# A change to a kernel

A Trainium2 kernel in raw Bass. Each change is traced through the code before it is run; then its result is given, and at the end why.

## The inputs

From the reference program:

~~~python
kernel_name = 'mk_xattn_ffn_d1_seqx_r4_293de5'
~~~

The reference program's inputs, by name, type and shape:

~~~text
x: float32 [2, 512, 512]
ctx_2048: float32 [2, 1024, 512]
L0_xattn_Wq: float32 [512, 512]
L0_xattn_bq: float32 [512]
L0_xattn_Wkv: float32 [512, 1024]
L0_xattn_bkv: float32 [1024]
L0_xattn_Wp: float32 [512, 512]
L0_xattn_bp: float32 [512]
L0_ffn_Wg: float32 [8, 512, 512]
L0_ffn_Wu: float32 [8, 512, 512]
L0_ffn_Wd: float32 [8, 512, 512]
L0_ffn_Wr: float32 [512, 8]
L0_ffn_temperature: float32 [1]
~~~

## The kernel

This version passes the check below. Parts that the changes do not touch are left out, as marked.

~~~python
import concourse.bass as bass
from concourse import mybir
from contextlib import ExitStack
import numpy as np
F32, F16, BF16 = mybir.dt.float32, mybir.dt.float16, mybir.dt.bfloat16
I16, I32 = mybir.dt.int16, mybir.dt.int32
ALU = mybir.AluOpType
ACT = mybir.ActivationFunctionType
AX = mybir.AxisListType
P = 128
T, S, D = 1024, 2048, 512
H, HD = 16, 32
E, F = 8, 512
DK = D // P
QT, KT = T // P, S // P
SG = S // 512
WS = 64.0
PS = 2.0 ** 14
ROUND = 1.5 * 2.0 ** 23
LN255 = float(np.log(255.0))
PASSES = ((0, 0), (0, 1), (1, 0))
LN_EPS = 1e-5
RSQRT_GUESS = 0x5F3759DF
GOLDEN_CENTER = float(1.0 / np.e)
# ... lines 25 to 38 stand in the diff
    out_t = out.rearrange("b (t p) d -> p (b t) d", p=P)
    w_rows = [w.rearrange("e (c p) n -> e p c n", p=P) for w in (A_wg, A_wu, A_wd)]
    ctx = ExitStack()
    with ctx:
        def sb(name, shape, dt=F32):
            return ctx.enter_context(nc.sbuf_tensor(name, shape, dt))
        def sem(name):
            return ctx.enter_context(nc.semaphore(name))
        keys_region = sb("keys_region", [P, H * S // 2])
        query_region = sb("query_region", [P, DK * S])
# ... lines 49 to 65 stand in the diff
        ctx_T = view(work, 4096, 2048, F16, "p (l c k) -> p l c k", l=2, c=DK)
# ... lines 67 to 74 stand in the diff
        wq_hl = view(work, 4096, 2048, F16, "p (l c n) -> p l c n", l=2, c=DK)
# ... lines 76 to 87 stand in the diff
        x_bias = view(work, 9728, 512, F32)
        x1 = view(work, 10240, 512, F32)
        x1_norm = view(work, 10752, 512, F32)
        x1_hl = view(work, 11264, 512, F16, "p (l d) -> p l d", l=2)
        wp_hl = view(work, 12288, 2048, F16, "p (l c n) -> p l c n", l=2, c=DK)
        w_raw = [view(keys_region, 2048 * m, 2048, F32, "p (c n) -> p c n", c=DK) for m in range(3)]
        w_hl = [[view(keys_region, 6144 + 2048 * (3 * e + m), 2048, F16, "p (l c n) -> p l c n", l=2, c=DK)
                 if 3 * e + m < 5 else
                 view(query_region, 0, 2048, F16, "p (l c n) -> p l c n", l=2, c=DK)
                 for m in range(3)] for e in range(2)]
        hid_T = [view(query_region, 2048 + 2048 * c, 2048, F16, "p (l f t) -> p l f t", l=2, f=DK) for c in range(2)]
        tanh_g = [view(work, 512 * s, 512, F32) for s in range(2)]
        gate_1 = [view(work, 1024 + 512 * s, 512, F32) for s in range(2)]
# ... lines 101 to 114 stand in the diff
        ln_a, ln_b = (sb(n, [P, QT]) for n in ("ln_a", "ln_b"))
# ... lines 116 to 129 stand in the diff
        lower_tri = sb("lower_tri", [P, E, E])
        g_sum, g_none, g_has = (sb(n, [P, QT]) for n in ("g_sum", "g_none", "g_has"))
        w_now = sb("w_now", [P, QT, 2])
        psum = ctx.enter_context(nc.psum_tensor("psum", [P, 8, 512], F32))
        def bank(b):
            return psum[:, b, :]
        def bank16(b, dt):
            return psum[:, b, :].bitcast(dt)
        ctx_in, small_in, x_in, wq_in, wp_in = (sem(n) for n in ("ctx_in", "small_in", "x_in", "wq_in", "wp_in"))
        wkv_in = [sem(f"wkv_in{n}") for n in range(2)]
        dve_step, act_step, pool_step = sem("dve_step"), sem("act_step"), sem("pool_step")
        ident_ready = sem("ident_ready")
# ... lines 142 to 146 left out
        k_used = [sem(f"k_used{b}") for b in range(2)]
        k_cut_ready = sem("k_cut_ready")
        kT_full = [sem(f"kT_full{b}") for b in range(2)]
        kT_out = [sem(f"kT_out{b}") for b in range(2)]
        v_full = sem("v_full")
        v_out = [sem(f"v_out{b}") for b in range(2)]
        v_rounded, vT_full, v_ready = sem("v_rounded"), sem("vT_full"), sem("v_ready")
        wq_hi, wq_ready, wp_scaled, wp_hi, wp_ready = (
            sem(n) for n in ("wq_hi", "wq_ready", "wp_scaled", "wp_hi", "wp_ready"))
        x_norm_ready, x_hi, x_cut, xT_full, tokT_ready = (
# ... lines 157 to 167 stand in the diff
        w_hi = [sem(f"w_hi{m}") for m in range(3)]
        w_ready = [sem(f"w_ready{m}") for m in range(3)]
        gate_full, up_full, tanh_ready = sem("gate_full"), sem("up_full"), sem("tanh_ready")
        hidden_ready = [sem(f"hidden_ready{b}") for b in range(2)]
        hid_hi, hid_cut, down_full = sem("hid_hi"), sem("hid_cut"), sem("down_full")
        down_out = [[sem(f"down_out{c}{b}") for b in range(2)] for c in range(2)]
        stored, sp_passed = sem("stored"), sem("sp_passed")
        block = ctx.enter_context(nc.Block())
        @block.sync
        def _(sp):
            def passed():
                sp.sem_inc(sp_passed, 1)
# ... lines 180 to 196 left out
            sp.dma_start(wq_raw, A_wq.rearrange("(c p) n -> p c n", p=P)).then_inc(wq_in, 16)
            sp.dma_start(bq_all, A_bq.partition_broadcast(P)).then_inc(wq_in, 16)
            sp.dma_start(wp_raw, A_wp.rearrange("(c p) n -> p c n", p=P)).then_inc(wp_in, 16)
            def transpose_tile(i, first):
                for h in range(H):
                    u = H * i + h
                    sp.wait_ge(probs_ready, u + 1)
                    passed()
# ... lines 205 to 211 stand in the diff
            sp.wait_ge(scores_full, 4 * H * QT)
            for m in range(3):
                sp.dma_start(w_raw[m], w_rows[m][0]).then_inc(w_in[m], 16)
            with sp.Fori(1, E) as e:
                for m in range(3):
                    sp.wait_ge(w_ready[m], e)
# ... lines 218 to 220 left out
            for t in range(QT):
                c, b = t // 4, t % 2
                sp.wait_ge(down_out[c][b], 2 * (E - 1) + (t % 4) // 2 + 1)
                sp.dma_start(out_t[:, t, :], resid[:, t, :]).then_inc(stored, 16)
# ... lines 225 to 242 stand in the diff
        def _(act):
            for n in range(2):
                act.wait_ge(wkv_in[n], 16)
# ... lines 246 to 251 stand in the diff
                for c in (1, 3):
                    act.wait_ge(ctxT_full, 4 * g + c + 1)
                    nc.scalar.activation(ctx_T[:, :, c, :], bank16(1, F16).rearrange("p (l k) -> p l k", l=2),
                                         ACT.Copy).then_inc(ctxT_out[1], 1)
                for s in range(DK):
                    act.wait_ge(k_full, 4 * g + s + 1)
                    act.wait_ge(k_used[s % 2], 2 * g + s // 2)
                    nc.scalar.activation(k_raw[s % 2], bank(2 + s % 2), ACT.Copy, scale=1.0 / WS).then_inc(k_out[s % 2], 1)
                for s in range(DK):
                    act.wait_ge(v_full, 4 * g + s + 1)
                    nc.scalar.activation(v_T[:, s, bass.ds(g * 512, 512)], bank(4 + s % 2), ACT.Identity,
                                         bias=bv_col[:, s:s + 1], scale=1.0 / WS).then_inc(v_out[s % 2], 1)
# ... lines 264 to 275 stand in the diff
            with act.Fori(0, QT // 2) as i:
                for s in range(2):
                    act.wait_ge(x_norm_ready, 2 * i + s + 1)
# ... lines 279 to 284 left out
            act.wait_ge(wp_scaled, 1)
            nc.scalar.activation(wp_hl[:, 0], wp_raw, ACT.Copy).then_inc(wp_hi, 1)
# ... lines 287 to 324 stand in the diff
            with act.Fori(1, QT) as i:
# ... lines 326 to 332 stand in the diff
            nc.scalar.activation(g_w[:, :, :], g_dist[:, :, :], ACT.Exp, scale=-1.0 / 0.1).then_inc(dist_exp, 1)
            nc.scalar.activation(g_fb[:, :, :], g_dist[:, :, :], ACT.Exp, scale=-1.0 / 0.3).then_inc(dist_exp, 1)
            def cut_weights(e, par):
                for m in range(3):
                    act.wait_ge(w_in[m], 16 * e + 16)
                    nc.scalar.activation(w_hl[par][m][:, 0], w_raw[m], ACT.Copy, scale=WS).then_inc(w_hi[m], 1)
# ... lines 339 to 361 left out
        def _(dve):
            own = Steps(dve, dve_step)
            for n in range(2):
                part = slice(n * D, (n + 1) * D)
# ... lines 366 to 372 left out
            def heads(v):
                return v.rearrange("p (h d) -> p h d", h=H)
            def each(v):
                return v.unsqueeze(2).to_broadcast([P, H, HD])
            key_steps = 9
            head = own.n
            with dve.Fori(0, SG) as g:
                dve.wait_ge(ctx_hi, g + 1)
                nc.vector.tensor_tensor(ctx_hl[:, 1], ctx_raw, ctx_hl[:, 0], ALU.subtract).then_inc(ctx_cut, 1)
                for c in (0, 2):
                    dve.wait_ge(ctxT_full, 4 * g + c + 1)
                    nc.vector.tensor_copy(ctx_T[:, :, c, :], bank16(0, F16).rearrange("p (l k) -> p l k", l=2)
                                          ).then_inc(ctxT_out[0], 1)
# ... lines 386 to 409 stand in the diff
                dve.wait_ge(v_out[b], 2 * SG)
            own.link(nc.vector.tensor_reduce(v_amax[:, :], v_T, AX.X, ALU.max, apply_absolute_value=True))
# ... lines 412 to 416 left out
            dve.wait_ge(dve_step, own.base + own.n)
# ... lines 418 to 425 left out
            def rsqrt_steps(own, n):
                var, half_y = ln_a[:, 0:n], ln_b[:, 0:n]
                y = ln_rstd[:, 0:n]
                own.mark(nc.vector.tensor_copy(ln_mean[:, 0:n], ln_mv[:, 0:n, 0]))
                own.link(nc.vector.tensor_scalar(var, ln_mv[:, 0:n, 1], LN_EPS, None, ALU.add))
                own.link(nc.vector.tensor_scalar(y.bitcast(I32), var.bitcast(I32), 1, None, ALU.logical_shift_right))
                own.link(nc.vector.tensor_scalar(y.bitcast(I32), y.bitcast(I32), -1.0, float(RSQRT_GUESS),
                                                 ALU.mult, ALU.add))
                for _ in range(3):
                    own.link(nc.vector.tensor_tensor(half_y, y, y, ALU.mult))
                    own.link(nc.vector.tensor_tensor(half_y, half_y, var, ALU.mult))
                    own.link(nc.vector.tensor_scalar(half_y, half_y, -0.5, 1.5, ALU.mult, ALU.add))
                    own.link(nc.vector.tensor_tensor(y, y, half_y, ALU.mult))
# ... lines 439 to 445 stand in the diff
            q_scale = float(1.0 / np.sqrt(np.float32(HD)))
            own.link(nc.vector.tensor_scalar(bq_all, bq_all, q_scale, None, ALU.mult))
            dve.wait_ge(v_ready, 4 + 4)
            head = own.base + own.n
            with dve.Fori(0, QT // 2) as i:
                for s in range(2):
                    row = resid[:, bass.ds(2 * i + s, 1), :].rearrange("p a d -> p (a d)")
                    dve.wait_ge(x_cut, 2 * i + s)
                    nc.vector.tensor_scalar(x_norm, row, ln_mean[:, bass.ds(2 * i + s, 1)],
                                            ln_rstd[:, bass.ds(2 * i + s, 1)], ALU.subtract, ALU.mult).then_inc(x_norm_ready, 1)
                    dve.wait_ge(x_hi, 2 * i + s + 1)
                    nc.vector.tensor_tensor(x_hl[s][:, 1, :], x_norm, x_hl[s][:, 0, :], ALU.subtract).then_inc(x_cut, 1)
# ... lines 458 to 460 left out
            dve.wait_ge(dve_step, own.base + own.n)
            dve.sem_inc(wp_scaled, 1)
# ... lines 463 to 561 stand in the diff
            own.link(nc.vector.reciprocal(g_inh[:, :, :], g_inh[:, :, :]))
            own.link(nc.vector.tensor_scalar(g_tmp[:, :, :], g_inh[:, :, :], GOLDEN_CENTER, None, ALU.subtract))
            own.link(nc.vector.tensor_scalar(g_dist[:, :, :], g_tmp[:, :, :], -1.0, None, ALU.mult))
            nc.vector.tensor_tensor(g_dist[:, :, :], g_dist[:, :, :], g_tmp[:, :, :], ALU.max).then_inc(dist_ready, 1)
# ... lines 566 to 633 left out
            base = own.base + own.n
# ... lines 635 to 639 left out
            base += per_pair * (E // 2 - 1)
            expert(E - 2, 0, base, True)
# ... lines 642 to 647 stand in the diff
                    for a, b in passes:
                        ins = nc.tensor.matmul(out, lhs(a, c), rhs(b, c), start=n == 0, stop=n == last)
                        n += 1
                return ins
            pe.wait_ge(ident_ready, 2)
            with pe.Fori(0, SG) as g:
                pe.wait_ge(ctx_cut, g + 1)
                for c in range(DK):
                    pe.wait_ge(ctxT_out[c % 2], 2 * g + c // 2)
                    for part in range(2):
                        for s in range(DK):
                            ins = nc.tensor.transpose(bank16(c % 2, F16)[:, part * 512 + s * P:part * 512 + s * P + P],
# ... lines 660 to 664 left out
                for s in range(DK):
                    pe.wait_ge(k_out[s % 2], 2 * g + s // 2)
                    product(bank(2 + s % 2), lambda a, c: ctx_T[:, a, c, s * P:s * P + P],
                            lambda b, c: wkv_hl[:, b, c, 0:D]).then_inc(k_full, 1)
                for s in range(DK):
                    pe.wait_ge(v_out[s % 2], 2 * g + s // 2)
                    product(bank(4 + s % 2), lambda a, c: wkv_hl[:, a, c, D + s * P:D + s * P + P],
                            lambda b, c: ctx_T[:, b, c, :]).then_inc(v_full, 1)
# ... lines 673 to 681 stand in the diff
                pe.wait_ge(kT_out[b], 4 * SG)
# ... lines 683 to 690 stand in the diff
                for s in range(2):
                    pe.wait_ge(x_cut, 2 * i + s + 1)
                    pe.wait_ge(tokT_ready, 2 * i)
                    for part in range(2):
                        for c in range(DK):
                            ins = nc.tensor.transpose(bank16(s, F16)[:, (part * DK + c) * P:(part * DK + c + 1) * P],
                                                      x_hl[s][:, part, c * P:c * P + P], ident_h[:, :])
                    ins.then_inc(xT_full, 1)
            pe.wait_ge(tokT_ready, QT)
            pe.wait_ge(wq_ready, 1)
            def queries(i, s):
                product(bank(2 + s), lambda a, c: tok_T[:, a, c, bass.ds(i * P, P)],
                        lambda b, c: wq_hl[:, b, c, :]).then_inc(q_full, 1)
# ... lines 704 to 713 stand in the diff
            with pe.Fori(0, QT // 2 - 1) as i:
                for s in range(2):
# ... lines 716 to 722 left out
            def values(i, h):
                pe.wait_ge(probsT_in[h % 4], 64 * i + 16 * (h // 4 + 1))
                for t in range(KT):
                    ins = nc.tensor.matmul(bank(6)[:, h * HD:h * HD + HD], p_T[h % 4][:, t, :],
                                           v_int[:, t, h * HD:h * HD + HD], start=t == 0, stop=t == KT - 1)
                ins.then_inc(pv_done, 1)
            def transpose_rows(src):
                for part in range(2):
                    for c in range(DK):
                        ins = nc.tensor.transpose(bank16(7, F16)[:, (part * DK + c) * P:(part * DK + c + 1) * P],
# ... lines 733 to 768 stand in the diff
                        values(i, h - 3)
                    elif not first:
# ... lines 771 to 775 left out
                attention_tile(i, False)
            for h in range(H - 3, H):
# ... lines 778 to 784 stand in the diff
                    c, f = k // 4, k % 4
                    toks = slice(c * 512, c * 512 + 512)
# ... lines 787 to 790 left out
                    product(bank(k % 2), lambda a, d: gate[:, a, d, cols], lambda b, d: tok_T[:, b, d, toks]).then_inc(gate_full, 1)
# ... lines 792 to 823 left out
~~~

## The check

Each version is built for the chip and then run in the instruction-level simulator with its race detector on. The run must end, and the outputs must be finite and agree with the reference within bounds. A version can fail by a data race, a semaphore race, a deadlock, NaN or inf, wrong values, a read of memory that it has not written, or a refusal by the build. The simulator fills memory that was never written with NaN and refuses most reads of bytes that still belong to an earlier tile.

## Change 1, to the kernel above

~~~diff
--- before.py
+++ after.py
@@ -25,14 +25,16 @@
 GOLDEN_LOWER = float(0.5 - np.log(4.0 / 3.0))
 GOLDEN_UPPER = 0.5
 class Steps:
-    def __init__(self, engine, sem, base=0):
-        self.engine, self.sem, self.base, self.n = engine, sem, base, 0
+    def __init__(self, engine, sem, base=0, passed=None):
+        self.engine, self.sem, self.base, self.n, self.passed = engine, sem, base, 0, passed
     def mark(self, instruction):
         self.n += 1
         instruction.then_inc(self.sem, 1)
     def link(self, instruction):
         self.mark(instruction)
         self.engine.wait_ge(self.sem, self.base + self.n)
+        if self.passed:
+            self.passed()
 def xattn_moe(nc, A_x, A_ctx, A_wq, A_bq, A_wkv, A_bkv, A_wp, A_bp, A_wg, A_wu, A_wd, A_wr, A_temp, out):
     x_t = A_x.rearrange("b (t p) d -> p (b t) d", p=P)
     ctx_g = A_ctx.rearrange("b (g s p) d -> (b g) p s d", p=P, s=DK)
@@ -49,17 +51,17 @@
         token_region = sb("token_region", [P, DK * T])
         work = sb("work", [P, 14400])
         resid = sb("resid", [P, QT, D])
-        v_int = sb("v_int", [P, KT, D], BF16)
+        v_int = sb("v_int", [P, KT, D], F16)
         def view(region, at, words, dt, pattern=None, **dims):
             v = region[:, at:at + words]
             if dt != F32:
                 v = v.bitcast(dt)
             return v.rearrange(pattern, **dims) if pattern else v
-        key_parts = view(keys_region, 0, H * S // 2, BF16, "p (h k) -> p h k", h=H)
+        key_parts = view(keys_region, 0, H * S // 2, F16, "p (h k) -> p h k", h=H)
         v_T = view(query_region, 0, DK * S, F32, "p (m k) -> p m k", m=DK)
-        q_int = view(query_region, 0, H * T // 2, BF16, "p (h q) -> p h q", h=H)
+        q_int = view(query_region, 0, H * T // 2, F16, "p (h q) -> p h q", h=H)
         wkv_raw = view(token_region, 0, DK * 2 * D, F32, "p (c n) -> p c n", c=DK)
-        v_T_int = view(token_region, 0, DK * S // 2, BF16, "p (m k) -> p m k", m=DK)
+        v_T_int = view(token_region, 0, DK * S // 2, F16, "p (m k) -> p m k", m=DK)
         tok_T = view(token_region, 0, DK * T, F16, "p (l c t) -> p l c t", l=2, c=DK)
         ctx_raw = view(work, 0, 2048, F32, "p (s d) -> p s d", s=DK)
         ctx_hl = view(work, 2048, 2048, F16, "p (l s d) -> p l s d", l=2, s=DK)
@@ -67,8 +69,7 @@
         wkv_hl = view(work, 6144, 4096, F16, "p (l c n) -> p l c n", l=2, c=DK)
         k_raw = [view(work, 10240 + 512 * s, 512, F32) for s in range(2)]
         k_work = view(work, 11264, 512, F32)
-        k_rest = view(work, 11776, 512, F32)
-        k_cut = [view(work, 12288 + 768 * s, 768, BF16, "p (h r d) -> p h r d", h=H, r=3) for s in range(2)]
+        k_cut = [view(work, 11776 + 512 * s, 512, F16, "p (h r d) -> p h r d", h=H, r=2) for s in range(2)]
         bk_all = view(work, 13824, 512, F32)
         wq_raw = view(work, 0, 2048, F32, "p (c n) -> p c n", c=DK)
         wp_raw = view(work, 2048, 2048, F32, "p (c n) -> p c n", c=DK)
@@ -76,12 +77,12 @@
         x_norm = view(work, 6144, 512, F32)
         x_hl = [view(work, 6656 + 512 * s, 512, F16, "p (l d) -> p l d", l=2) for s in range(2)]
         q_raw = view(work, 7680, 512, F32)
-        q_cut = [view(work, 8192 + 768 * s, 768, BF16, "p (h r d) -> p h r d", h=H, r=3) for s in range(2)]
+        q_cut = [view(work, 8192 + 512 * s, 512, F16, "p (h r d) -> p h r d", h=H, r=2) for s in range(2)]
         x_T = [view(work, 9728 + 512 * s, 512, F16, "p (l c t) -> p l c t", l=2, c=DK) for s in range(2)]
         bq_all = view(work, 11264, 512, F32)
         p_int = [view(work, 1024 * s, 1024, I16) for s in range(2)]
-        p_bf = [view(work, 2048 + 1024 * s, 1024, BF16) for s in range(2)]
-        p_T = [view(work, 4096 + 1024 * s, 1024, BF16, "p (t q) -> p t q", t=KT) for s in range(4)]
+        p_half = [view(work, 2048 + 1024 * s, 1024, F16) for s in range(2)]
+        p_T = [view(work, 4096 + 1024 * s, 1024, F16, "p (t q) -> p t q", t=KT) for s in range(4)]
         att = view(work, 8192, 512, F32)
         att_hl = view(work, 8704, 512, F16, "p (l d) -> p l d", l=2)
         att_T = view(work, 9216, 512, F16, "p (l c t) -> p l c t", l=2, c=DK)
@@ -101,14 +102,13 @@
         hidden = [view(work, 2048 + 512 * s, 512, F32) for s in range(2)]
         ident_f = sb("ident_f", [P, P])
         ident_h = sb("ident_h", [P, P], F16)
-        ident_b = sb("ident_b", [P, P], BF16)
         bp_all = sb("bp_all", [P, D])
         bv_col = sb("bv_col", [P, DK])
         wr_raw = sb("wr_raw", [P, DK, E])
         wr_hl = sb("wr_hl", [P, 2, DK, E], F16)
         temp = sb("temp", [P, 1])
         r_temp = sb("r_temp", [P, 1])
-        k_amax, k_step, k_rstep = (sb(n, [P, H]) for n in ("k_amax", "k_step", "k_rstep"))
+        k_amax, k_step, k_rstep, k_step_w = (sb(n, [P, H]) for n in ("k_amax", "k_step", "k_rstep", "k_step_w"))
         v_amax, v_step, v_rstep, v_fold = (sb(n, [P, DK]) for n in ("v_amax", "v_step", "v_rstep", "v_fold"))
         ln_stats = sb("ln_stats", [P, QT, 6])
         ln_mv = sb("ln_mv", [P, QT, 2])
@@ -116,14 +116,18 @@
         ln_rstd = sb("ln_rstd", [P, QT])
         ln_mean = sb("ln_mean", [P, QT])
         q_amax, q_rstep = (sb(n, [P, H]) for n in ("q_amax", "q_rstep"))
-        q_step = sb("q_step", [P, QT, H])
-        q_step_now = sb("q_step_now", [P, H])
-        s_max = sb("s_max", [P, 4])
-        s_nmax = sb("s_nmax", [P, 1])
+        q_step = sb("q_step", [P, QT, 2, H])
+        q_step_now = sb("q_step_now", [P, 2, H])
+        ln255 = sb("ln255", [P, 1])
+        s_part = sb("s_part", [P, 3])
+        s_max = sb("s_max", [P, 2])
         exp_bias = sb("exp_bias", [P, 2])
-        p_sum = sb("p_sum", [P, H, 2])
+        p_part = sb("p_part", [P, H, 3])
+        p_sum = sb("p_sum", [P, H])
         p_rsum = sb("p_rsum", [P, H])
-        logits = sb("logits", [P, QT, E])
+        ln1_stats = sb("ln1_stats", [P, 6])
+        ln1_mv = sb("ln1_mv", [P, 2])
+        ln1_var, ln1_y, ln1_t = (sb(n, [P, 1]) for n in ("ln1_var", "ln1_y", "ln1_t"))
         g_inh, g_dist, g_w, g_zone, g_fb, g_tmp, g_rank = (
             sb(n, [P, QT, E]) for n in ("g_inh", "g_dist", "g_w", "g_zone", "g_fb", "g_tmp", "g_rank"))
         g_gt, g_eq = (view(work, 4096 + 512 * n, 512, F32, "p (t a b) -> p t a b", t=QT, a=E) for n in range(2))
@@ -157,11 +161,14 @@
             sem(n) for n in ("x_norm_ready", "x_hi", "x_cut", "xT_full", "tokT_ready"))
         q_full, q_out, q_rounded, q_cut_ready = (sem(n) for n in ("q_full", "q_out", "q_rounded", "q_cut_ready"))
         qT_full, qT_out = sem("qT_full"), sem("qT_out")
-        scores_full, bias_ready, exp_done = sem("scores_full"), sem("bias_ready"), sem("exp_done")
+        scores_full, max_ready, exp_done = sem("scores_full"), sem("max_ready"), sem("exp_done")
         probs_ready, pv_done = sem("probs_ready"), sem("pv_done")
         probsT_in = [sem(f"probsT_in{b}") for b in range(4)]
         att_ready, att_cut, misc_full, misc_out = (sem(n) for n in ("att_ready", "att_cut", "misc_full", "misc_out"))
         att_hi, x1_normed, x1_hi, x1_cut = sem("att_hi"), sem("x1_normed"), sem("x1_hi"), sem("x1_cut")
+        x_bias_ready, x1_stats, pool_passed = sem("x_bias_ready"), sem("x1_stats"), sem("pool_passed")
+        pe_passed = sem("pe_passed")
+        logits_full = sem("logits_full")
         neg_exp, dist_ready, dist_exp = sem("neg_exp"), sem("dist_ready"), sem("dist_exp")
         tri_ready = sem("tri_ready")
         w_in = [sem(f"w_in{m}") for m in range(3)]
@@ -205,7 +212,7 @@
                     if not first or h >= 4:
                         sp.wait_ge(pv_done, u - 3)
                         passed()
-                    sp.dma_start_transpose(p_T[h % 4], p_bf[h % 2]).then_inc(probsT_in[h % 4], 16)
+                    sp.dma_start_transpose(p_T[h % 4], p_half[h % 2]).then_inc(probsT_in[h % 4], 16)
             transpose_tile(0, True)
             with sp.Fori(1, QT) as i:
                 transpose_tile(i, False)
@@ -225,18 +232,40 @@
             sp.wait_ge(stored, 16 * QT)
         @block.gpsimd
         def _(pool):
+            def passed():
+                pool.sem_inc(pool_passed, 1)
             own = Steps(pool, pool_step)
+            norm_steps = 15
+            nc.gpsimd.memset(ln255[:, :], LN255).then_inc(ident_ready, 1)
             own.link(nc.gpsimd.memset(ident_f[:, :], 0.0))
             own.link(nc.gpsimd.affine_select(out=ident_f[:, :], in_=ident_f[:, :], compare_op=ALU.not_equal, fill=1.0,
                                              base=0, pattern=[[-1, P]], channel_multiplier=1))
             nc.gpsimd.tensor_copy(ident_h[:, :], ident_f[:, :]).then_inc(ident_ready, 1)
-            nc.gpsimd.tensor_copy(ident_b[:, :], ident_f[:, :]).then_inc(ident_ready, 1)
             own.link(nc.gpsimd.memset(lower_tri[:, :, :], 1.0))
             nc.gpsimd.affine_select(out=lower_tri[:, :, :], in_=lower_tri[:, :, :], compare_op=ALU.is_gt, fill=0.0,
                                     base=0, pattern=[[1, E], [-1, E]], channel_multiplier=0).then_inc(tri_ready, 1)
+            head = own.n
+            pool.wait_ge(small_in, 80)
+            pool.wait_ge(x_norm_ready, QT)
             with pool.Fori(0, QT) as j:
+                row = resid[:, bass.ds(j, 1), :].rearrange("p a d -> p (a d)")
+                nc.gpsimd.tensor_tensor(x_bias, row, bp_all[:, :], ALU.add).then_inc(x_bias_ready, 1)
                 pool.wait_ge(att_hi, j + 1)
                 nc.gpsimd.tensor_tensor(att_hl[:, 1, :], att, att_hl[:, 0, :], ALU.subtract).then_inc(att_cut, 1)
+                pool.wait_ge(x1_stats, j + 1)
+                passed()
+                own = Steps(pool, pool_step, head + norm_steps * j, passed)
+                var, y, t = ln1_var[:, :], ln1_y[:, :], ln1_t[:, :]
+                own.link(nc.gpsimd.tensor_scalar(var, ln1_mv[:, 1:2], LN_EPS, None, ALU.add))
+                own.link(nc.gpsimd.tensor_scalar(y.bitcast(I32), var.bitcast(I32), -0.5, float(RSQRT_GUESS), ALU.mult, ALU.add))
+                for _ in range(3):
+                    own.link(nc.gpsimd.tensor_tensor(t, y, y, ALU.mult))
+                    own.link(nc.gpsimd.tensor_tensor(t, t, var, ALU.mult))
+                    own.link(nc.gpsimd.tensor_scalar(t, t, -0.5, 1.5, ALU.mult, ALU.add))
+                    own.link(nc.gpsimd.tensor_tensor(y, y, t, ALU.mult))
+                nc.gpsimd.tensor_scalar(x1_norm, x1, ln1_mv[:, 0:1], y, ALU.subtract, ALU.mult).then_inc(x1_normed, 1)
+                own.link(nc.gpsimd.tensor_copy(row, x1))
+                assert own.n == norm_steps
                 pool.wait_ge(x1_hi, j + 1)
                 nc.gpsimd.tensor_tensor(x1_hl[:, 1, :], x1_norm, x1_hl[:, 0, :], ALU.subtract).then_inc(x1_cut, 1)
         @block.scalar
@@ -246,6 +275,7 @@
                 part = slice(n * D, (n + 1) * D)
                 nc.scalar.activation(wkv_hl[:, 0, :, part], wkv_raw[:, :, part], ACT.Copy, scale=WS).then_inc(wkv_hi, 1)
             act.wait_ge(small_in, 80)
+            act.wait_ge(ident_ready, 2)
             with act.Fori(0, SG) as g:
                 act.wait_ge(ctx_in, 16 * g + 16)
                 nc.scalar.activation(ctx_hl[:, 0], ctx_raw, ACT.Copy).then_inc(ctx_hi, 1)
@@ -264,12 +294,12 @@
                     for b in range(2):
                         act.wait_ge(kT_full[s % 2], 4 * g + 2 * (s // 2) + b + 1)
                         nc.scalar.activation(
-                            key_parts[0:96, 8 * b:8 * b + 8, bass.ds(g * 512 + s * P, P)],
-                            bank16(6 + b, BF16)[0:96, :].rearrange("p (h k) -> p h k", h=8),
+                            key_parts[0:64, 8 * b:8 * b + 8, bass.ds(g * 512 + s * P, P)],
+                            bank16(6 + b, F16)[0:64, :].rearrange("p (h k) -> p h k", h=8),
                             ACT.Copy).then_inc(kT_out[b], 1)
             for j in range(1, 8, 2):
                 act.wait_ge(vT_full, j + 1)
-                nc.scalar.activation(v_int[:, 2 * j:2 * j + 2, :], bank16(j, BF16).rearrange("p (t d) -> p t d", t=2),
+                nc.scalar.activation(v_int[:, 2 * j:2 * j + 2, :], bank16(j, F16).rearrange("p (t d) -> p t d", t=2),
                                      ACT.Copy).then_inc(v_ready, 1)
             act.wait_ge(wq_in, 32)
             nc.scalar.activation(wq_hl[:, 0], wq_raw, ACT.Copy, scale=WS).then_inc(wq_hi, 1)
@@ -287,38 +317,39 @@
             with act.Fori(0, QT) as i:
                 for b in range(2):
                     act.wait_ge(qT_full, 2 * i + b + 1)
-                    nc.scalar.activation(q_int[0:96, 8 * b:8 * b + 8, bass.ds(i * P, P)],
-                                         bank16(4 + b, BF16)[0:96, :].rearrange("p (h q) -> p h q", h=8),
+                    nc.scalar.activation(q_int[0:64, 8 * b:8 * b + 8, bass.ds(i * P, P)],
+                                         bank16(4 + b, F16)[0:64, :].rearrange("p (h q) -> p h q", h=8),
                                          ACT.Copy).then_inc(qT_out, 1)
             def misc_copy(j, n, dst, src):
-                act.wait_ge(misc_full, 4 * j + n + 1)
+                act.wait_ge(misc_full, 3 * j + n + 1)
                 nc.scalar.activation(dst, src, ACT.Copy).then_inc(misc_out, 1)
             def after_attention(j, h):
                 if h == 4:
                     act.wait_ge(att_ready, j + 1)
                     nc.scalar.activation(att_hl[:, 0, :], att, ACT.Copy).then_inc(att_hi, 1)
-                if h == 11:
+                if h == 7:
+                    misc_copy(j, 0, att_T, bank16(7, F16).rearrange("p (l c t) -> p l c t", l=2, c=DK))
+                if h == 12:
                     act.wait_ge(x1_normed, j + 1)
                     nc.scalar.activation(x1_hl[:, 0, :], x1_norm, ACT.Copy).then_inc(x1_hi, 1)
-                if h == 6:
-                    misc_copy(j, 0, att_T, bank16(7, F16).rearrange("p (l c t) -> p l c t", l=2, c=DK))
-                if h == 13:
+                if h == 15:
                     misc_copy(j, 2, tok_T[:, :, :, bass.ds(j * P, P)],
                               bank16(7, F16).rearrange("p (l c t) -> p l c t", l=2, c=DK))
-                if h == 15:
-                    misc_copy(j, 3, logits[:, bass.ds(j, 1), :].rearrange("p a e -> p (a e)"), bank(7)[:, 0:E])
             def attention_tile(i, first):
                 for h in range(H):
                     u = H * i + h
-                    act.wait_ge(bias_ready, u + 1)
+                    act.wait_ge(max_ready, u + 1)
+                    nc.scalar.activation(exp_bias[:, h % 2:h % 2 + 1], s_max[:, h % 2:h % 2 + 1], ACT.Identity,
+                                         bias=ln255[:, :], scale=q_step_now[:, 1, h:h + 1]).then_inc(act_step, 1)
+                    act.wait_ge(act_step, u + 1)
                     if not first or h >= 2:
                         act.wait_ge(probs_ready, u - 1)
-                    for half in range(2):
-                        slot = (2 * h + half) % 3
+                    for part, (piece, pieces) in enumerate(((0, 1), (1, 1), (2, 2))):
+                        b = (4 * h + piece) % 6
                         nc.scalar.activation(
-                            p_int[h % 2][:, half * 1024:half * 1024 + 1024].rearrange("p (b k) -> p b k", b=2),
-                            psum[:, 2 * slot:2 * slot + 2, :], ACT.Exp, bias=exp_bias[:, h % 2:h % 2 + 1],
-                            scale=q_step_now[:, h:h + 1], accum_out=p_sum[:, h, half:half + 1]).then_inc(exp_done, 1)
+                            p_int[h % 2][:, piece * 512:(piece + pieces) * 512].rearrange("p (b k) -> p b k", b=pieces),
+                            psum[:, b:b + pieces, :], ACT.Exp, bias=exp_bias[:, h % 2:h % 2 + 1],
+                            scale=q_step_now[:, 0, h:h + 1], accum_out=p_part[:, h, part:part + 1]).then_inc(exp_done, pieces)
                     if not first:
                         after_attention(i - 1, h)
             attention_tile(0, True)
@@ -326,7 +357,6 @@
                 attention_tile(i, False)
             for h in range(H):
                 after_attention(QT - 1, h)
-            flat = "p t e -> p (t e)"
             act.wait_ge(dist_ready, 1)
             nc.scalar.activation(g_inh[:, :, :], g_tmp[:, :, :], ACT.Exp, scale=-1.0).then_inc(neg_exp, 1)
             act.wait_ge(dist_ready, 2)
@@ -386,24 +416,22 @@
                 own = Steps(dve, dve_step, head + key_steps * DK * g)
                 for s in range(DK):
                     dve.wait_ge(k_out[s % 2], 2 * g + s // 2 + 1)
-                    add = nc.vector.tensor_tensor(k_work, k_raw[s % 2], bk_all, ALU.add)
-                    own.link(add)
+                    own.link(nc.vector.tensor_tensor(k_work, k_raw[s % 2], bk_all, ALU.add))
+                    dve.sem_inc(k_used[s % 2], 1)
                     own.link(nc.vector.tensor_reduce(k_amax[:, :], heads(k_work), AX.X, ALU.max,
                                                      apply_absolute_value=True))
                     own.link(nc.vector.tensor_scalar(k_step[:, :], k_amax[:, :], 1.0 / 127.0, 1e-8, ALU.mult, ALU.max))
                     own.link(nc.vector.reciprocal(k_rstep[:, :], k_step[:, :]))
                     own.link(nc.vector.tensor_tensor(heads(k_work), heads(k_work), each(k_rstep[:, :]), ALU.mult))
+                    own.mark(nc.vector.tensor_scalar(k_step_w[:, :], k_step[:, :], WS, None, ALU.mult))
                     own.link(nc.vector.tensor_scalar(k_work, k_work, ROUND, ROUND, ALU.add, ALU.subtract))
-                    own.link(nc.vector.tensor_tensor(heads(k_work), heads(k_work), each(k_step[:, :]), ALU.mult))
+                    own.link(nc.vector.tensor_tensor(heads(k_work), heads(k_work), each(k_step_w[:, :]), ALU.mult))
                     dve.wait_ge(kT_full[s % 2], 4 * g + 2 * (s // 2))
                     cut = k_cut[s % 2]
                     own.link(nc.vector.tensor_copy(cut[:, :, 0, :], heads(k_work)))
-                    sub = nc.vector.tensor_tensor(heads(k_rest), heads(k_work), cut[:, :, 0, :], ALU.subtract)
-                    sub.then_inc(k_used[s % 2], 1)
-                    dve.wait_ge(k_used[s % 2], 2 * g + s // 2 + 1)
-                    own.link(nc.vector.tensor_copy(cut[:, :, 1, :], heads(k_rest)))
-                    nc.vector.tensor_tensor(cut[:, :, 2, :], heads(k_rest), cut[:, :, 1, :], ALU.subtract
+                    nc.vector.tensor_tensor(cut[:, :, 1, :], heads(k_work), cut[:, :, 0, :], ALU.subtract
                                             ).then_inc(k_cut_ready, 1)
+                    dve.wait_ge(k_cut_ready, 4 * g + s + 1)
                 assert own.n == key_steps * DK
             own = Steps(dve, dve_step, head + key_steps * DK * SG)
             for b in range(2):
@@ -439,7 +467,7 @@
             rsqrt_steps(own, QT)
             for j in range(0, 8, 2):
                 dve.wait_ge(vT_full, j + 1)
-                nc.vector.tensor_copy(v_int[:, 2 * j:2 * j + 2, :], bank16(j, BF16).rearrange("p (t d) -> p t d", t=2)
+                nc.vector.tensor_copy(v_int[:, 2 * j:2 * j + 2, :], bank16(j, F16).rearrange("p (t d) -> p t d", t=2)
                                       ).then_inc(v_ready, 1)
             dve.wait_ge(wq_hi, 1)
             nc.vector.scalar_tensor_tensor(wq_hl[:, 1], wq_raw, WS, wq_hl[:, 0], ALU.mult, ALU.subtract).then_inc(wq_ready, 1)
@@ -463,99 +491,86 @@
             dve.wait_ge(wp_hi, 1)
             nc.vector.tensor_tensor(wp_hl[:, 1], wp_raw, wp_hl[:, 0], ALU.subtract).then_inc(wp_ready, 1)
             head = own.base + own.n
-            query_steps = 6
+            query_steps = 7
             with dve.Fori(0, QT // 2) as i:
                 own = Steps(dve, dve_step, head + 2 * query_steps * i)
                 for s in range(2):
-                    step = q_step[:, bass.ds(2 * i + s, 1), :].rearrange("p a h -> p (a h)")
+                    step, minus_step = (q_step[:, bass.ds(2 * i + s, 1), n, :].rearrange("p a h -> p (a h)") for n in range(2))
                     dve.wait_ge(q_full, 2 * i + s + 1)
                     link = nc.vector.scalar_tensor_tensor(q_raw, bank(2 + s), q_scale / WS, bq_all, ALU.mult, ALU.add)
                     own.link(link)
                     dve.sem_inc(q_out, 1)
                     own.link(nc.vector.tensor_reduce(q_amax[:, :], heads(q_raw), AX.X, ALU.max, apply_absolute_value=True))
                     own.link(nc.vector.tensor_scalar(q_amax[:, :], q_amax[:, :], 1.0 / 127.0, 1e-8, ALU.mult, ALU.max))
-                    own.mark(nc.vector.tensor_copy(step, q_amax[:, :]))
+                    own.mark(nc.vector.tensor_scalar(step, q_amax[:, :], 1.0 / WS, None, ALU.mult))
+                    own.mark(nc.vector.tensor_scalar(minus_step, q_amax[:, :], -1.0 / WS, None, ALU.mult))
                     own.link(nc.vector.reciprocal(q_rstep[:, :], q_amax[:, :]))
                     own.link(nc.vector.tensor_tensor(heads(q_raw), heads(q_raw), each(q_rstep[:, :]), ALU.mult))
                     dve.wait_ge(qT_full, 4 * i)
-                    nc.vector.tensor_scalar(q_cut[s], heads(q_raw).unsqueeze(2).to_broadcast([P, H, 3, HD]), ROUND, ROUND,
+                    nc.vector.tensor_scalar(q_cut[s], heads(q_raw).unsqueeze(2).to_broadcast([P, H, 2, HD]), ROUND, ROUND,
                                             ALU.add, ALU.subtract).then_inc(q_cut_ready, 1)
                     dve.wait_ge(q_cut_ready, 2 * i + s + 1)
                 assert own.n == 2 * query_steps
             base = head + query_steps * QT
-            def convert(i, h, first):
-                dve.wait_ge(exp_done, 2 * (H * i + h) + 2)
+            def convert(i, h, own):
+                dve.wait_ge(exp_done, 4 * (H * i + h) + 4)
+                own.mark(nc.vector.tensor_reduce(p_sum[:, h:h + 1], p_part[:, h, :], AX.X, ALU.add))
                 if h >= 2:
                     dve.wait_ge(probsT_in[(h - 2) % 4], 64 * i + 16 * ((h - 2) // 4 + 1))
-                elif not first:
+                else:
                     dve.wait_ge(probsT_in[(h - 2) % 4], 64 * i)
-                nc.vector.tensor_copy(p_bf[h % 2], p_int[h % 2]).then_inc(probs_ready, 1)
+                nc.vector.tensor_copy(p_half[h % 2], p_int[h % 2]).then_inc(probs_ready, 1)
             def after_attention(j, h, own):
+                if h == 2:
+                    own.link(nc.vector.reciprocal(p_rsum[:, :], p_sum[:, :]))
                 if h == 3:
                     dve.wait_ge(pv_done, H * j + H)
                     nc.vector.tensor_tensor(heads(att), heads(bank(6)), each(p_rsum[:, :]), ALU.mult).then_inc(att_ready, 1)
-                if h == 5:
-                    own.mark(nc.vector.tensor_tensor(x_bias, resid[:, bass.ds(j, 1), :].rearrange("p a d -> p (a d)"),
-                                                     bp_all[:, :], ALU.add))
-                if h == 9:
-                    dve.wait_ge(dve_step, own.base + own.n)
-                    dve.wait_ge(misc_full, 4 * j + 2)
+                if h == 11:
+                    dve.wait_ge(x_bias_ready, j + 1)
+                    dve.wait_ge(misc_full, 3 * j + 2)
                     own.link(nc.vector.scalar_tensor_tensor(x1, bank(7), 1.0 / PS, x_bias, ALU.mult, ALU.add))
-                    own.link(nc.vector.bn_stats(ln_stats[:, 0, :], x1))
+                    own.link(nc.vector.bn_stats(ln1_stats[:, :], x1))
                     dve.sem_inc(misc_out, 1)
-                    nc.vector.tensor_copy(resid[:, bass.ds(j, 1), :].rearrange("p a d -> p (a d)"), x1)
-                    own.link(nc.vector.bn_aggr(ln_mv[:, 0, :], ln_stats[:, 0, :]))
-                    rsqrt_steps(own, 1)
-                    nc.vector.tensor_scalar(x1_norm, x1, ln_mean[:, 0:1], ln_rstd[:, 0:1], ALU.subtract, ALU.mult
-                                            ).then_inc(x1_normed, 1)
+                    nc.vector.bn_aggr(ln1_mv[:, :], ln1_stats[:, :]).then_inc(x1_stats, 1)
             def attention_tile(i, base, first):
                 own = Steps(dve, dve_step, base)
                 for h in range(H):
                     u = H * i + h
-                    banks = [2 * ((2 * h + half) % 3) for half in range(2)]
+                    if h >= 2:
+                        convert(i, h - 2, own)
+                    elif not first:
+                        convert(i - 1, H + h - 2, own)
+                    if h in (0, H // 2):
+                        half = slice(h, h + H // 2)
+                        own.mark(nc.vector.tensor_copy(
+                            q_step_now[:, :, half], q_step[:, bass.ds(i, 1), :, half].rearrange("p a n h -> p (a n) h")))
+                    banks = [(4 * h + piece) % 6 for piece in range(4)]
                     dve.wait_ge(scores_full, 4 * u + 2)
-                    nc.vector.tensor_reduce(s_max[:, 0:1], psum[:, banks[0]:banks[0] + 2, :], AX.XY, ALU.max)
-                    for b in range(2):
-                        dve.wait_ge(scores_full, 4 * u + 3 + b)
-                        red = nc.vector.tensor_reduce(s_max[:, 1 + b:2 + b], bank(banks[1] + b), AX.X, ALU.max)
-                    if h:
-                        red.then_inc(dve_step, 1)
-                        own.n += 1
-                        convert(i, h - 1, first)
-                    else:
-                        own.link(red)
-                        if not first:
-                            dve.wait_ge(exp_done, 2 * u)
-                            own.link(nc.vector.tensor_tensor(p_rsum[:, :], p_sum[:, :, 0], p_sum[:, :, 1], ALU.add))
-                            own.mark(nc.vector.reciprocal(p_rsum[:, :], p_rsum[:, :]))
-                        own.link(nc.vector.tensor_copy(q_step_now[:, :], q_step[:, bass.ds(i, 1), :].rearrange("p a h -> p (a h)")))
-                    dve.wait_ge(dve_step, own.base + own.n)
-                    if not first or h:
-                        dve.wait_ge(bias_ready, u)
-                    own.link(nc.vector.tensor_reduce(s_nmax[:, :], s_max[:, 0:3], AX.X, ALU.max, negate=True))
-                    nc.vector.tensor_scalar(exp_bias[:, h % 2:h % 2 + 1], s_nmax[:, :], q_step_now[:, h:h + 1], LN255,
-                                            ALU.mult, ALU.add).then_inc(bias_ready, 1)
-                    if h == 0 and not first:
-                        convert(i - 1, H - 1, False)
+                    nc.vector.tensor_reduce(s_part[:, 0:1], psum[:, banks[0]:banks[0] + 2, :], AX.XY, ALU.max)
+                    for piece in (2, 3):
+                        dve.wait_ge(scores_full, 4 * u + piece + 1)
+                        red = nc.vector.tensor_reduce(s_part[:, piece - 1:piece], bank(banks[piece]), AX.X, ALU.max)
+                    own.link(red)
+                    nc.vector.tensor_reduce(s_max[:, h % 2:h % 2 + 1], s_part[:, :], AX.X, ALU.max).then_inc(max_ready, 1)
                     if not first:
                         after_attention(i - 1, h, own)
                 return own.n
             base += attention_tile(0, base, True)
-            per_tile = 2 * H + 3 + 20
+            per_tile = 2 * H + 2 + 3
             with dve.Fori(1, QT) as i:
                 assert attention_tile(i, base + per_tile * (i - 1), False) == per_tile
             base += per_tile * (QT - 1)
             own = Steps(dve, dve_step, base)
-            dve.wait_ge(exp_done, 2 * H * QT)
-            own.link(nc.vector.tensor_tensor(p_rsum[:, :], p_sum[:, :, 0], p_sum[:, :, 1], ALU.add))
-            own.link(nc.vector.reciprocal(p_rsum[:, :], p_rsum[:, :]))
-            convert(QT - 1, H - 1, False)
+            for h in (H - 2, H - 1):
+                convert(QT - 1, h, own)
+            dve.wait_ge(dve_step, own.base + own.n)
             for h in range(H):
                 after_attention(QT - 1, h, own)
             def tokens(v):
                 return v.unsqueeze(2).to_broadcast([P, QT, E])
-            dve.wait_ge(misc_out, 4 * QT)
-            zs = nc.vector.tensor_scalar(g_tmp[:, :, :], logits[:, :, :], 1.0 / WS, r_temp[:, 0:1], ALU.mult, ALU.mult)
+            dve.wait_ge(logits_full, 1)
+            zs = nc.vector.tensor_scalar(g_tmp[:, :, :], bank(0)[:, 0:QT * E].rearrange("p (t e) -> p t e", t=QT), 1.0 / WS, r_temp[:, 0:1], ALU.mult, ALU.mult)
             zs.then_inc(dist_ready, 1)
             dve.wait_ge(neg_exp, 1)
             own.link(nc.vector.tensor_scalar(g_inh[:, :, :], g_inh[:, :, :], 1.0, None, ALU.add))
@@ -642,6 +657,8 @@
             expert(E - 1, 1, base + 9, False)
         @block.tensor
         def _(pe):
+            def passed():
+                pe.sem_inc(pe_passed, 1)
             def product(out, lhs, rhs, pieces=DK, passes=PASSES):
                 n, last = 0, len(passes) * pieces - 1
                 for c in range(pieces):
@@ -673,9 +690,10 @@
                     pe.wait_ge(k_cut_ready, 4 * g + s + 1)
                     for b in range(2):
                         pe.wait_ge(kT_out[b], 4 * g + s)
+                        passed()
                         for h in range(8):
-                            ins = nc.tensor.transpose(bank16(6 + b, BF16)[0:96, h * P:h * P + P],
-                                                      k_cut[s % 2][:, 8 * b + h].rearrange("p r d -> p (r d)"), ident_b[:, :])
+                            ins = nc.tensor.transpose(bank16(6 + b, F16)[0:64, h * P:h * P + P],
+                                                      k_cut[s % 2][:, 8 * b + h].rearrange("p r d -> p (r d)"), ident_h[:, :])
                         ins.then_inc(kT_full[s % 2], 1)
             pe.wait_ge(v_rounded, 1)
             for b in range(2):
@@ -683,8 +701,8 @@
             for j in range(8):
                 for t in range(2):
                     for m in range(DK):
-                        ins = nc.tensor.transpose(bank16(j, BF16)[:, t * 512 + m * P:t * 512 + m * P + P],
-                                                  v_T_int[:, m, (2 * j + t) * P:(2 * j + t + 1) * P], ident_b[:, :])
+                        ins = nc.tensor.transpose(bank16(j, F16)[:, t * 512 + m * P:t * 512 + m * P + P],
+                                                  v_T_int[:, m, (2 * j + t) * P:(2 * j + t + 1) * P], ident_h[:, :])
                 ins.then_inc(vT_full, 1)
             pe.wait_ge(v_ready, 8)
             with pe.Fori(0, QT // 2) as i:
@@ -704,10 +722,11 @@
             def transpose_queries(i, s):
                 pe.wait_ge(q_cut_ready, i + 1)
                 pe.wait_ge(qT_out, 2 * i)
+                passed()
                 for b in range(2):
                     for h in range(8):
-                        ins = nc.tensor.transpose(bank16(4 + b, BF16)[0:96, h * P:h * P + P],
-                                                  q_cut[s][:, 8 * b + h].rearrange("p r d -> p (r d)"), ident_b[:, :])
+                        ins = nc.tensor.transpose(bank16(4 + b, F16)[0:64, h * P:h * P + P],
+                                                  q_cut[s][:, 8 * b + h].rearrange("p r d -> p (r d)"), ident_h[:, :])
                     ins.then_inc(qT_full, 1)
             queries(0, 0)
             queries(1, 1)
@@ -733,36 +752,35 @@
                                                   src[:, part, c * P:c * P + P], ident_h[:, :])
                 ins.then_inc(misc_full, 1)
             def after_attention(j, h):
-                if h in (6, 8, 13, 15):
-                    pe.wait_ge(misc_out, 4 * j + (6, 8, 13, 15).index(h))
-                if h == 6:
+                if h == 7:
+                    pe.wait_ge(misc_out, 3 * j)
                     pe.wait_ge(att_cut, j + 1)
                     transpose_rows(att_hl)
-                if h == 8:
-                    pe.wait_ge(misc_out, 4 * j + 1)
-                    product(bank(7), lambda a, c: att_T[:, a, c, :], lambda b, c: wp_hl[:, b, c, :]).then_inc(misc_full, 1)
-                if h == 13:
+                if h in (9, 10):
+                    if h == 9:
+                        pe.wait_ge(misc_out, 3 * j + 1)
+                    for n, (c, (a, b)) in enumerate((c, ab) for c in (2 * (h - 9), 2 * (h - 9) + 1) for ab in PASSES):
+                        ins = nc.tensor.matmul(bank(7), att_T[:, a, c, :], wp_hl[:, b, c, :],
+                                               start=h == 9 and n == 0, stop=h == 10 and n == 5)
+                    if h == 10:
+                        ins.then_inc(misc_full, 1)
+                if h == 15:
+                    pe.wait_ge(misc_out, 3 * j + 2)
                     pe.wait_ge(x1_cut, j + 1)
                     transpose_rows(x1_hl)
-                if h == 15:
-                    pe.wait_ge(misc_out, 4 * j + 3)
-                    product(bank(7)[:, 0:E], lambda a, c: tok_T[:, a, c, bass.ds(j * P, P)],
-                            lambda b, c: wr_hl[:, b, c, :]).then_inc(misc_full, 1)
-            last_of_slot = {0: 30, 1: 31, 2: 29}
             def attention_tile(i, first):
                 for h in range(H):
-                    u = H * i + h
-                    for half in range(2):
-                        n = 2 * h + half
-                        slot = n % 3
-                        if n >= 3:
-                            pe.wait_ge(exp_done, 2 * H * i + n - 2)
+                    for piece in range(4):
+                        n = 4 * h + piece
+                        if n >= 6:
+                            pe.wait_ge(exp_done, 4 * H * i + n - 5)
                         elif not first:
-                            pe.wait_ge(exp_done, 2 * H * (i - 1) + last_of_slot[slot] + 1)
-                        for b in range(2):
-                            at = (2 * half + b) * 512
-                            nc.tensor.matmul(bank(2 * slot + b), q_int[0:96, h, bass.ds(i * P, P)],
-                                             key_parts[0:96, h, at:at + 512], start=True, stop=True).then_inc(scores_full, 1)
+                            last = max(m for m in range(4 * H) if m % 6 == n)
+                            pe.wait_ge(exp_done, 4 * H * (i - 1) + last + 1)
+                        passed()
+                        nc.tensor.matmul(bank(n % 6), q_int[0:64, h, bass.ds(i * P, P)],
+                                         key_parts[0:64, h, piece * 512:piece * 512 + 512], start=True, stop=True
+                                         ).then_inc(scores_full, 1)
                     if h >= 3:
                         if h == 3 and not first:
                             pe.wait_ge(att_ready, i)
@@ -778,7 +796,12 @@
                 values(QT - 1, h)
             for h in range(H):
                 after_attention(QT - 1, h)
-            pe.wait_ge(misc_out, 4 * QT)
+            pe.wait_ge(misc_out, 3 * QT)
+            for t in range(QT):
+                ins = product(bank(0)[:, t * E:t * E + E], lambda a, c: tok_T[:, a, c, t * P:t * P + P],
+                              lambda b, c: wr_hl[:, b, c, :])
+            ins.then_inc(logits_full, 1)
+            pe.wait_ge(dist_ready, 1)
             def expert(e, par):
                 gate, up, down = w_hl[par]
                 for k in range(8):
~~~

### Trace

1. Hunks in order.
 - `Steps` gains `passed`.
 - `v_int`, `key_parts`, `q_int`, `v_T_int` and `p_T` turn F16. `k_cut` and `q_cut` go from 3 BF16 parts to 2 F16 parts. `ident_b` goes.
 - New tiles: `k_step_w`, `ln255`, `s_part`, `p_part`, `ln1_*`. `q_step` gains a sign axis, and `p_sum` shrinks to [P, H].
 - Semaphores: `max_ready` replaces `bias_ready`; `x_bias_ready`, `x1_stats`, `logits_full` are new.
 - SP transposes `p_half`.
 - Pool takes over `x_bias`, the LN rsqrt and the resid copy.
 - ACT copies 64 rows, computes `exp_bias`, and runs Exp in pieces of 1, 1 and 2 banks.
 - DVE: new K cut, new Q steps, `convert` delayed by two heads, `p_sum` reduced in `convert`, reciprocal at h == 2.
 - PE: scores per bank modulo 6, projection split over h 9 and 10, logits at the end in bank 0.

2. Precision parts. The K value is multiplied by `k_step_w` = 64·step, and `q_cut` repeats the integer twice, so 2·32 = 64 rows give 64·q·k. The scale is `q_amax/WS`. Integers to 127 and probabilities to 255 are exact in F16. Transposes put F16 into F16 PSUM views of rows 0:64, and both readers take 0:64. The factor 64 cancels.

3. Identity. `ident_ready` gets +1 from `ln255` and +1 from `ident_h`; ACT and PE wait for 2, which needs both. No reader of `ident_b` appears in the new lines.

4. K loop. `own.link(add)` waits before `sem_inc(k_used)`, so `k_raw` has been read. Links and marks: add, reduce, scalar, reciprocal, mult, mark, round, mult, copy = 9 = `key_steps`. The last subtract reads `k_work`, and `wait_ge(k_cut_ready, 4*g + s + 1)` precedes the next add. Closed by that line.

5. Q loop. link, reduce, scalar, two marks, reciprocal and mult make 7 = `query_steps`. Both signs of `q_step` are written for each of 8 tiles.

6. Score banks. Head 0 uses 0..3, head 1 uses 4,5,0,1, head 2 uses 2,3,4,5. The two-bank Exp starts at (4h+2)%6 = 2, 0, 4 and never wraps. Piece n=6 waits `exp_done` ≥ 1, when bank 0 has been read by Exp; that Exp followed `max_ready`, so DVE had finished too. At n=63 the wait is 58, piece 57 done, bank 3. On the next tile, n=0 waits for last=60, i.e. 61 in the tile. Head 15's third Exp adds 2 and reaches 64; a wait of 63 or 64 is met by it. Closed.

7. `exp_bias`: s_max·(−step/64)+ln255. ACT waits `max_ready` u+1, then `act_step` u+1 before the Exps. The slot reused two heads later is guarded by head h−1's `act_step` wait, issued after head h−2's Exps. The copy to `q_step_now` at h 0 and 8 is marked, and `own.link(red)` waits for it before `s_max` is written. The old half's readers finished, because `convert` at heads 0 and 1 waited for the earlier tile's Exps.

8. `s_part`: the `s_max` reduction of head h reads it, and head h+1 rewrites it. Is that ordered? No DVE wait on `max_ready` stands between them. Both are on VectorE; the Trainium skill says ACT and DVE are strict FIFO queues, and its VectorE page says that a next op starts after the pipe drains, or earlier if it is not held, but warns only of same-engine read-after-write. A write behind an earlier read streams later. The old code kept a `bias_ready` wait for its like, so this remains a moderate race risk.

9. Pool LN. Per tile: 1+1+12+1 = 15 links, equal to `norm_steps`. `x1_norm` precedes the linked resid copy. DVE writes the next `x1` after `x_bias_ready` j+1, issued after that link, so `x1` and `ln1_mv` are free. `x_bias` at 9728 lies on the old `wkv_hl` and the `x_T[0]` view; the `x_norm_ready` ≥ 8 wait is past `v_ready`. No use of `x_T` is printed.

10. Misc chain for tile j. PE h=7 waits 3j, ACT h=7 raises 3j+1, PE h=9 waits 3j+1, PE h=10 raises `misc_full` 3j+2, DVE h=11 waits for it and raises `misc_out` 3j+2, PE h=15 waits for that and ACT h=15 raises 3j+3. Pool runs between DVE h=11 and ACT h=12. No cycle appears.

11. Logits. Eight groups in bank 0 at columns 8t, each complete before the next. `start` clears bits, not data (the Trainium skill, PSUM page), so earlier columns stay. `logits_full` rises on the last one.

12. `p_sum`. Who holds it when the reciprocal reads it? In tile i: h=0 runs `convert(i - 1, 14)`, h=1 runs `convert(i - 1, 15)`. Now p_sum[0..15] is all tile i−1. At h=2 the body first runs `if h >= 2: convert(i, h - 2, own)`, i.e. `convert(i, 0)`, whose first instruction is `tensor_reduce(p_sum[:, 0:1], p_part[:, 0, :])`. `p_part[:, 0]` holds tile i's sums by then, since `exp_done` ≥ 4·16i+4 was waited. Only at the end of h=2 comes `after_attention(i - 1, 2, own)` with `reciprocal(p_rsum, p_sum)`.

13. Is it saved anywhere? `p_sum` has one slot per head and no parity. The reciprocal is issued after head 2's `own.link(red)`, so it is fully ordered after the overwrite. At i=1 `p_rsum[0]` is 1/sum of tile 1, while bank 6 columns 0:32 hold head 0 of tile 0. At h=3 `att` multiplies them. The same happens at i=4 (tile 3) and i=7 (tile 6). Tile 7 is drained outside the loop and is right. Count check: 16 + 16 + 2 + 1 + 2 = 37 = `per_tile`, so the assert does not object.

14. Size. The sum is of exp(s − max)·255 for a different token, so head 0 of seven tiles is scaled by a ratio of unrelated row sums. That goes through the projection into `x1`, the LN, the router and the experts. Values stay finite. Averaging over 2048 keys makes attention small, which leaves a little room within bounds, but routing can amplify it.

15. Weighing. The stale-free but wrong denominator of step 12 is certain on every schedule. The `s_part` reuse of step 8 is a possible race report, since no wait orders it. Counts and waits elsewhere close. The forecast is a run that ends with finite, wrong outputs.

Verdict before the run: it gives wrong values (chance of passing: 12 in 100).

### Result

The version was refused by the build.

~~~text
AssertionError: ran out of SBUF while allocating tensor lower_tri (dt.float32[128, 8, 8]); need 256B, have 160B (base=229184, top=229344)
  line 844, in kernel: xattn_moe(nc, *args, out)
  line 134, in xattn_moe: lower_tri = sb("lower_tri", [P, E, E])
  line 46, in sb: return ctx.enter_context(nc.sbuf_tensor(name, shape, dt))
~~~

## Why change 1 failed

Another version passed the same check. Against the failing version (the hunks that bear on the fault; 3 others are left out):

~~~diff
--- before.py
+++ after.py
@@ -49,7 +49,7 @@
         keys_region = sb("keys_region", [P, H * S // 2])
         query_region = sb("query_region", [P, DK * S])
         token_region = sb("token_region", [P, DK * T])
-        work = sb("work", [P, 14400])
+        work = sb("work", [P, 13824])
         resid = sb("resid", [P, QT, D])
         v_int = sb("v_int", [P, KT, D], F16)
         def view(region, at, words, dt, pattern=None, **dims):
@@ -70,7 +70,7 @@
         k_raw = [view(work, 10240 + 512 * s, 512, F32) for s in range(2)]
         k_work = view(work, 11264, 512, F32)
         k_cut = [view(work, 11776 + 512 * s, 512, F16, "p (h r d) -> p h r d", h=H, r=2) for s in range(2)]
-        bk_all = view(work, 13824, 512, F32)
+        bk_all = view(work, 12800, 512, F32)
         wq_raw = view(work, 0, 2048, F32, "p (c n) -> p c n", c=DK)
         wp_raw = view(work, 2048, 2048, F32, "p (c n) -> p c n", c=DK)
         wq_hl = view(work, 4096, 2048, F16, "p (l c n) -> p l c n", l=2, c=DK)
@@ -90,7 +90,7 @@
         x1 = view(work, 10240, 512, F32)
         x1_norm = view(work, 10752, 512, F32)
         x1_hl = view(work, 11264, 512, F16, "p (l d) -> p l d", l=2)
-        wp_hl = view(work, 12288, 2048, F16, "p (l c n) -> p l c n", l=2, c=DK)
+        wp_hl = view(work, 11776, 2048, F16, "p (l c n) -> p l c n", l=2, c=DK)
         w_raw = [view(keys_region, 2048 * m, 2048, F32, "p (c n) -> p c n", c=DK) for m in range(3)]
         w_hl = [[view(keys_region, 6144 + 2048 * (3 * e + m), 2048, F16, "p (l c n) -> p l c n", l=2, c=DK)
                  if 3 * e + m < 5 else
~~~

The rule is in the message: `lower_tri` needs 256 B per partition and 160 B remain below top 229344.

The base 229184 is a multiple of 32. With each tile padded to 32 B (inferred), the changes to tiles placed before `lower_tri` are:
- Added: `q_step` 512, `p_part` and `p_sum` together 128, `k_step_w` 64, `q_step_now` 64, `ln255` 32, `s_part` 32, `ln1_stats` 32, `ln1_mv` 32, and `ln1_var`, `ln1_y`, `ln1_t` 96.
- Removed: `ident_b` 256, `logits` 256, `s_nmax` 32.

The net is +448 B, so about 608 B stood free there before. `lower_tri`, `g_sum`, `g_none`, `g_has` and `w_now` need 256 + 96 + 64 = 416 B, which used to fit. Now they miss by 256 B. Narrowing `k_cut` and `q_cut` freed nothing, because both are views inside `work`, which stayed `[P, 14400]`.

The repair shrinks `work` to 13824 words, a gain of 2304 B. That is possible because `bk_all` moves to 12800, where `k_cut` ends, and `wp_hl` moves to 11776, where `x1_hl` ends, and itself ends at 13824. This cures the shortage.

On a chip. The build refuses this version, so no program exists and nothing reaches a chip.

The trace in hindsight. No step added up SBUF. Step 1 listed the new tiles and the later steps treated them as free.

The total could be formed. With 32 B padding, the printed tiles before `lower_tri` come to 212672 B. The Trainium skill's SBUF page gives 224 KiB active less 16 KiB of descriptor scratch, 212992 B. By that figure only 320 B remain for 416 B of tiles. The message's base is another 128 B higher than this count plus the scratch, which the printed lines do not explain.

Step 12's finding, the reciprocal at `if h == 2:` running after `convert(i, 0)` has overwritten `p_sum[:, 0:1]`, holds in the code but was not run, since the build fails first. Step 8's doubt about `s_part` was not run either. The printed hunks of the passing version touch neither.

Step 15 ranked a runtime fault first without asking whether the kernel could be allocated.

To carry over. When a change adds or widens separately allocated SBUF tiles in a nearly full kernel, add up the padded bytes per partition against the limit. Narrower views inside a region save nothing until the region itself shrinks.
